# A change to a kernel

A Trainium2 kernel in raw Bass. Each change is traced through the code before it is run; then its result is given, and at the end why.

## The inputs

From the reference program:

~~~python
kernel_name = 'mk_perceiver_d1_seqx_r2_6ea839'
~~~

The reference program's inputs, by name, type and shape:

~~~text
x: float32 [1, 512, 512]
ctx_1024: float32 [1, 8192, 512]
L0_xattn_Wq: float32 [512, 512]
L0_xattn_Wk: float32 [512, 512]
L0_xattn_Wv: float32 [512, 512]
L0_xattn_gru_wi: float32 [1536, 512]
L0_xattn_gru_wh: float32 [1536, 512]
L0_xattn_gru_bi: float32 [1536]
L0_xattn_gru_bh: float32 [1536]
L0_xattn_slot_norm_w: float32 [512]
L0_xattn_input_norm_w: float32 [512]
L0_attn_w_qkv: float32 [1536, 512]
L0_attn_w_out: float32 [512, 512]
L0_attn_q_norm_w: float32 [32]
L0_attn_k_norm_w: float32 [32]
L0_ffn_proj_w: float32 [6, 512]
L0_ffn_anchors: float32 [6, 6]
L0_ffn_routing_temp: float32 []
L0_ffn_w1: float32 [6, 512, 256]
L0_ffn_w2: float32 [6, 256, 512]
~~~

## The kernel

This version passes the check below. Parts that the changes do not touch are left out, as marked.

~~~python
from contextlib import ExitStack
import numpy as np
import concourse.bass as bass
from concourse import mybir
F32 = mybir.dt.float32
F16 = mybir.dt.float16
BF16 = mybir.dt.bfloat16
ALU = mybir.AluOpType
ACT = mybir.ActivationFunctionType
AX = mybir.AxisListType
P = 128
D = 512
C = D // P
K = 512
TT = K // P
# ... lines 16 to 19 left out
ITERS = 3
H = 16
HD = D // H
HG = H // 4
# ... lines 24 to 26 left out
EPS = 1e-6
LN_EPS = 1e-5
# ... lines 29 to 31 left out
S_X = 2.0 ** 10
# ... lines 33 to 52 left out
def slot_kernel(nc, x, ctx, wq, wk, wv, wi_t, wh_u, win_b, small, half, wqkv_t, wout_t, w1_t, w2,
                proj_t, out):
    stack = ExitStack()
    with stack:
        def sb(name, shape, dt=F32):
            return stack.enter_context(nc.sbuf_tensor(name, shape, dt))
        def sem(name):
            return stack.enter_context(nc.semaphore(name))
        pt_dram = nc.dram_tensor("pt_scratch", (NT, P, 2 * C * P), F16, kind="Internal").ap()
        wu_dram = nc.dram_tensor("weight_units", (UNITS, P, 2 * C * P), F16, kind="Internal").ap()
        pn = sb("pn", [P, NT * 2 * D], F16)
        pt = sb("pt", [P, RING, 2, C, P], F16)
        cx = sb("cx", [P, RING, D])
        wr = sb("wr", [P, WRING, 2, C, P], F16)
        h32 = sb("h32", [P, C, K])
        hs = sb("hs", [P, 2, C, K], F16)
        qu = sb("qu", [P, 2, C, K], F16)
        ea = sb("ea", [P, 4, K])
        ah = sb("ah", [P, 2, 2, K], F16)
        acc = sb("acc", [P, K])
        diag = sb("diag", [P, TT, P])
        rb = sb("rb", [P, K])
        sm = sb("sm", [P, SMALL])
# ... lines 76 to 82 stand in the diff
        identb, maskb = bm[:, 0:P], bm[:, P:2 * P]
        def pn_tile(t, part):
            return pn[:, bass.ds(t * (2 * D) + part * D, D)]
        def pn_w(t, part, c):
            return pn[:, bass.ds(t * (2 * D) + part * D + c * P, P)]
# ... lines 88 to 90 left out
        base = NT * D
# ... lines 92 to 101 left out
        wq_s = take(C * D).rearrange("p (c e) -> p c e", c=C)
        wk_s = take(C * D).rearrange("p (c e) -> p c e", c=C)
        wqk = take(C * D).rearrange("p (c e) -> p c e", c=C)
        winb = take(D)
        x_s = take(TT * D).rearrange("p (t d) -> p t d", t=TT)
        assert base >= 4 * D
        wqkv_s = region(0, C * 3 * D).rearrange("p (c e) -> p c e", c=C)
        hw_s = region(0, 12 * K).rearrange("p (q t) -> p q t", q=12)
        wout_s = region(C * 3 * D, C * D).rearrange("p (c e) -> p c e", c=C)
# ... lines 111 to 115 left out
        x1, xn, xnT, q_n, k_n, v_n = vals
# ... lines 117 to 119 left out
        attT = hs[:, :, :, :].bitcast(F32).rearrange("p a c k -> p (a c k)").rearrange("p (h t) -> p h t", h=HG)
        pT = qu[:, :, :, :].bitcast(F32).rearrange("p a c k -> p (a c k)").rearrange("p (s b k) -> p s b k", s=4, b=TT)
        rope_t = wr[:, :, :, :, :].bitcast(F32).rearrange("p s a c k -> p (s a c k)")[:, 0:6 * D].rearrange("p (s d) -> p s d", s=6)
        ps = [stack.enter_context(nc.psum_tensor(f"bank{i}", [P, 512], F32)) for i in range(8)]
# ... lines 124 to 128 left out
        slot_squares = (acc[:, :], rb[:, :], diag[:, :, :].rearrange("p a b -> p (a b)"), ea[:, 3])
        consts_in = sem("consts_in")
        x_in, wqk_in, wv_in, wi_in, wh_in = (sem(n) for n in ("x_in", "wqk_in", "wv_in", "wi_in", "wh_in"))
        ones_set = sem("ones_set")
        vec = sem("vec_step")
        pool_pow = sem("pool_pow")
        ln_stats = sem("ln_stats")
        x_normed = sem("x_normed")
        x_turned = sem("x_turned")
        slots_copied = sem("slots_copied")
        slots_high, slots_low = sem("slots_high"), sem("slots_low")
        wqk_mm, wqk_kept, wqk_sq = sem("wqk_mm"), sem("wqk_kept"), sem("wqk_sq")
# ... lines 141 to 149 left out
        unit_used = sem("unit_used")
# ... lines 151 to 157 left out
        slot_sq = sem("slot_sq")
# ... lines 159 to 171 left out
        tanh_r, tanh_z, tanh_n = sem("tanh_r"), sem("tanh_z"), sem("tanh_n")
        hid_set, n_in_set, h_new = sem("hid_set"), sem("n_in_set"), sem("h_new")
        gru_step = sem("gru_step")
        wqkv_in, x1_in, wout_in, w1_in, w2_in = (sem(n) for n in ("wqkv_in", "x1_in", "wout_in", "w1_in", "w2_in"))
# ... lines 176 to 182 stand in the diff
        o_mm = sem("o_mm")
        z_mm, z_tanh, l_sub, l_exp, w_set, w_turned, wT_kept = (
            sem(n) for n in ("z_mm", "z_tanh", "l_sub", "l_exp", "w_set", "w_turned", "wT_kept"))
        h_mm, h_act, wb_mm, hw_set, y_mm = (sem(n) for n in ("h_mm", "h_act", "wb_mm", "hw_set", "y_mm"))
        steps = [(hg, hh, i) for hg in range(HG) for hh in range(4) for i in range(TT)]
        NS = len(steps)
        LEAD = 3
# ... lines 190 to 195 stand in the diff
        junk = sb("junk", [P, D], F16)
        gb = sb("gb", [P, 3 * C])
        qk_rot = sem("qk_rot")
# ... lines 199 to 202 left out
        def keep_pT(act, n):
# ... lines 204 to 207 left out
            act.activation(pT[:, n % 4].rearrange("p b k -> p (b k)")[:, 0:w], ps[4 + n % 2][:, 0:w], ACT.Copy)\
                .then_inc(p_kept, 1)
        block = stack.enter_context(nc.Block())
        def iterations(eng, body):
            body(0, True)
            with eng.Fori(1, ITERS) as it:
                body(it, False)
        def tiles(eng, body, first=0, last=NG):
            with eng.Fori(first, last) as g:
# ... lines 217 to 220 left out
        def gate_unit(g, j):
            return w_units[:, bass.ds((g * GATE_LANES + j) * GU, GU)]
        def is_first(g):
# ... lines 224 to 235 stand in the diff
            for a in range(C):
                sp.dma_start(w_all[:, a, 0:3], wh_u[:, a]).then_inc(wh_in, 16)
            ctx_v = ctx[0].rearrange("(p t) d -> p (t d)", t=NT)
            def load_ctx(g, j):
                sp.dma_start(cx[:, j, :], ctx_v[:, bass.ds((g * RING + j) * D, D)]).then_inc(ctx_in[j], 16)
            for j in range(RING):
                load_ctx(0, j)
            for u in range(QK_UNITS):
                sp.wait_ge(unit_low, u + 1)
                sp.dma_start(wu_dram[u], wr[:, u].rearrange("p a c e -> p (a c e)")).then_inc(unit_stored[u], 16)
            def load_units(it, first, last):
                for u in range(first, last):
                    if is_first(it) and u < WRING:
                        sp.wait_ge(unit_stored[u], 16 if u < QK_UNITS else 16 * GATE_GROUPS)
                    else:
                        sp.wait_ge(unit_used, it * UNITS + (u - WRING + 1))
# ... lines 252 to 254 left out
            def store_tile(g, j):
                sp.wait_ge(kept, g * RING + j + 1)
                sp.dma_start(pt_dram[bass.ds(g * RING + j, 1)].rearrange("a p n -> p (a n)"),
                             pt[:, j].rearrange("p a c e -> p (a c e)")).then_inc(stored[j], 16)
            def store_unit(g, j):
                sp.wait_ge(unit_low, g * GATE_LANES + (QK_UNITS + j + 1))
                sp.dma_start(wu_dram[bass.ds(g * GATE_LANES + (QK_UNITS + j), 1)].rearrange("a p n -> p (a n)"),
                             wr[:, QK_UNITS + j].rearrange("p a c e -> p (a c e)")).then_inc(unit_stored[QK_UNITS + j], 16)
            def store_and_load(g, j):
                sp.wait_ge(part_low, g * RING + j + 1)
# ... lines 265 to 276 left out
            for s in stored:
                sp.wait_ge(s, 16 * (NG))
            for u in range(QK_UNITS, WRING):
                sp.wait_ge(unit_stored[u], 16 * GATE_GROUPS)
            load_units(0, QK_UNITS, UNITS)
            def load_pt(it, g, j):
                sp.wait_ge(scored, it * NT + (g * RING + (j + 1 - RING)))
                sp.dma_start(pt[:, j].rearrange("p a c e -> p (a c e)"),
                             pt_dram[bass.ds(g * RING + j, 1)].rearrange("a p n -> p (a n)")).then_inc(pt_in[j], 16)
            with sp.Fori(1, ITERS) as it:
                load_units(it, 0, QK_UNITS)
                tiles(sp, lambda g, j: load_pt(it, g, j))
                load_units(it, QK_UNITS, UNITS)
            for i in range(TT):
                sp.wait_ge(y_set, i + 1)
                sp.dma_start(out[0, i * P:(i + 1) * P, :], x1[:, i]).then_inc(out_stored, 16)
            sp.wait_ge(out_stored, 16 * TT)
        @block.gpsimd
        def _(pool):
# ... lines 296 to 302 stand in the diff
            power(st[:, 8:12], st[:, 12:16], 4, pool_pow)
            pool.wait_ge(norm_in, 1)
            power(st[:, 16:17], st[:, 18:19], 1, pool_pow)
# ... lines 306 to 311 stand in the diff
                def row_scale(g, j):
                    pool.wait_ge(row_sq, g * RING + j + 1)
                    pool.tensor_tensor(st[:, 44 + j:45 + j], st[:, 40 + j:41 + j], st[:, 1:2], ALU.add).then_inc(row_ms, 1)
                    pool.wait_ge(row_ms, g * RING + j + 1)
                    power(st[:, 44 + j:45 + j], st[:, 48 + j:49 + j], 1, row_r)
                def add(g, j):
# ... lines 318 to 320 left out
                    pool.tensor_tensor(acc[:, :], acc[:, :], ea[:, 2 + j % 2], ALU.add).then_inc(acc_done, 1)
                def with_scale(g, j):
                    row_scale(*ahead(g, j, LEAD_S))
                    add(g, j)
                if first:
# ... lines 326 to 328 left out
                    for j in range(RING):
                        add(NG - 1, j)
                else:
                    tiles(pool, add)
# ... lines 333 to 338 left out
            pool.wait_ge(updated, ITERS * NT)
            pool.dma_start(x1, x[0].rearrange("(t p) d -> p t d", p=P)).then_inc(x1_in, 16)
            pool.dma_start(wqkv_s, wqkv_t.rearrange("(c p) e -> p c e", p=P)).then_inc(wqkv_in, 16)
            pool.dma_start(wout_s, wout_t.rearrange("(c p) e -> p c e", p=P)).then_inc(wout_in, 16)
            pool.dma_start(w1_s, w1_t.rearrange("(c p) e -> p c e", p=P)).then_inc(w1_in, 16)
            pool.dma_start(w2_s, w2.rearrange("(q p) e -> p q e", p=P)).then_inc(w2_in, 16)
# ... lines 345 to 355 stand in the diff
                act.activation(dst, src, ACT.Copy, scale=scale).then_inc(done, 1)
            act.wait_ge(consts_in, 48)
            act.wait_ge(wqk_kept, C)
            act.activation(ea[:, :, :], wqk, ACT.Square, accum_out=st[:, 20:21]).then_inc(wqk_sq, 1)
            for c in range(C):
                act.wait_ge(x_turned, c + 1)
                act.activation(h32[:, c], ps[c][:, :], ACT.Copy).then_inc(slots_copied, 1)
                act.wait_ge(slots_copied, c + 1)
                split_high(hs[:, 0, c], h32[:, c], S_X, slots_high)
            for n in range(3 * C):
                c, gt = n // 3, n % 3
                act.wait_ge(g_mm, n + 1)
                act.activation(w_all[:, :, G_PLACE[gt], c, :], ps[4 + n % 4][:, :].rearrange("p (a e) -> p a e", a=C),
                               ACT.Copy, scale=sm[:, WIN + c:WIN + c + 1]).then_inc(g_kept, 1)
                act.wait_ge(g_kept, n + 1)
                if n == 0:
                    act.wait_ge(wqk_sq, 1)
# ... lines 373 to 382 left out
                if n == 5:
                    act.wait_ge(scales_set, 1)
                    for u in range(QK_UNITS):
                        split_high(wr[:, u, 0], wqk[:, :, u * P:(u + 1) * P], st[:, 24:25], unit_high)
            def gate_high(g, j):
# ... lines 388 to 391 left out
                act.activation(wr[:, QK_UNITS + j, 0].rearrange("p c e -> p (c e)"), gate_unit(g, j), ACT.Copy,
                               scale=st[:, 26:27]).then_inc(unit_high, 1)
            def square_slots(c):
                act.activation(slot_squares[c], h32[:, c], ACT.Square).then_inc(slot_sq, 1)
            def iteration(it, first):
# ... lines 397 to 403 stand in the diff
                def square(g, j):
                    act.wait_ge(ctx_in[j], 16 * g + 16)
                    act.activation(junk[:, :], cx[:, j, :], ACT.Square, scale=D ** -0.5 / S_X, accum_out=st[:, 40 + j:41 + j]).then_inc(row_sq, 1)
                def keep(g, j):
# ... lines 408 to 410 left out
                    act.activation(pt[:, j].rearrange("p a c e -> p (a c e)"), TP[j % 2][:, :].bitcast(F16), ACT.Copy)\
                        .then_inc(kept, 1)
                def soft(g, j):
                    act.wait_ge(nmaxed, it * NT + g * RING + j + 1)
                    act.activation(ea[:, j % 2], SC[j % 2][:, :], ACT.Exp, bias=st[:, 80 + j % 2:81 + j % 2],
                                   scale=st[:, 25:26], accum_out=st[:, 84 + j % 2:85 + j % 2]).then_inc(exped, 1)
                def high(g, j):
                    act.wait_ge(attn_set, it * NT + g * RING + j + 1)
                    act.activation(ah[:, j % 2, 0], ea[:, 2 + j % 2], ACT.Copy).then_inc(attn_high, 1)
# ... lines 420 to 447 left out
                else:
                    tiles(act, plain)
# ... lines 450 to 455 stand in the diff
                    act.wait_ge(unit_used, unit + 4)
                    if a == 0:
                        act.wait_ge(u_low, C * (it + 1))
                    else:
                        act.wait_ge(h_new, n)
# ... lines 461 to 481 stand in the diff
                act.wait_ge(s_max, n + 1)
                act.activation(ea[:, n % 4, 0:w], ps[n % 4][:, 0:w], ACT.Exp, bias=st[:, 56 + n % 4:57 + n % 4],
# ... lines 484 to 489 left out
            act.activation(rope_t[:, 0, 0:TT * NE], ps[0][:, 0:TT * NE], ACT.Tanh, scale=1 / QUANT_TEMP).then_inc(z_tanh, 1)
            act.wait_ge(l_sub, 1)
            act.activation(rope_t[:, 2, 128:128 + TT * NE], rope_t[:, 2, 64:64 + TT * NE], ACT.Exp).then_inc(l_exp, 1)
# ... lines 493 to 498 left out
        def _(dve):
            count = [0]
            def step(ins):
                count[0] += 1
                ins.then_inc(vec, 1)
# ... lines 504 to 521 stand in the diff
            dve.wait_ge(consts_in, 48)
# ... lines 523 to 529 stand in the diff
            step(dve.tensor_scalar(gb[:, 0:8], gb[:, 0:8], 0.5, None, ALU.mult))
            step(dve.tensor_scalar(gb[:, 8:12], sm[:, BH + 8:BH + 12], 0.5, None, ALU.mult))
            for c in range(C):
                dve.wait_ge(slots_high, c + 1)
                split_low(hs[:, 1, c], h32[:, c], S_X, hs[:, 0, c], slots_low)
            dve.wait_ge(norm_sum, 1)
            dve.tensor_scalar(st[:, 16:17], ps[0][:, 0:1], S_W ** -2, TINY, ALU.mult, ALU.add).then_inc(norm_in, 1)
            dve.wait_ge(pool_pow, 2)
            step(dve.reciprocal(st[:, 22:23], st[:, 18:19]))
            step(dve.tensor_scalar(st[:, 25:26], st[:, 22:23], SCALE * S_W / S_X ** 2, None, ALU.mult))
            step(dve.tensor_scalar(st[:, 28:29], st[:, 25:26], -1.0, None, ALU.mult))
            dve.tensor_copy(st[:, 24:25], st[:, 18:19]).then_inc(scales_set, 1)
            for u in range(QK_UNITS):
                dve.wait_ge(unit_high, u + 1)
                split_low(wr[:, u, 1], wqk[:, :, u * P:(u + 1) * P], st[:, 24:25], wr[:, u, 0], unit_low)
            dve.wait_ge(gate_sq, 4 * C)
            dve.reduce_sum(st[:, 21:22], st[:, 56:56 + 4 * C], AX.X).then_inc(gate_sq_sum, 1)
            dve.wait_ge(norm_sum, 2)
            dve.tensor_scalar(st[:, 17:18], ps[0][:, 8:9], S_W ** -2, TINY, ALU.mult, ALU.add).then_inc(norm_in, 1)
# ... lines 549 to 557 left out
            def iteration(it, first):
                def spread(n):
                    for i in range(TT):
                        dve.tensor_scalar(diag[:, i], ident, st[:, 36 + i:37 + i], None, ALU.mult).then_inc(diag_set, 1)
# ... lines 562 to 565 left out
                dve.tensor_scalar(st[:, 32:36], RED[:, 0:TT], 1 / D, EPS, ALU.mult, ALU.add).then_inc(sum_in, 1)
# ... lines 567 to 571 left out
                for f in range(C):
                    dve.wait_ge(unit_used, it * UNITS + f + 1)
                    dve.scalar_tensor_tensor(ea[:, f], QB[f][:, :], 1 / S_W, rb[:, :], ALU.mult, ALU.mult).then_inc(q_kept, 1)
# ... lines 575 to 577 left out
                def prepare(g, j):
                    t = g * RING + j
                    dve.wait_ge(row_r, t + 1)
                    dve.tensor_scalar(pn_tile(t, 0), cx[:, j], st[:, 48 + j:49 + j], None, ALU.mult).then_inc(part_high, 1)
                    dve.wait_ge(part_high, t + 1)
                    split_low(pn_tile(t, 1), cx[:, j], st[:, 48 + j:49 + j], pn_tile(t, 0), part_low)
                def maximum(g, j):
                    T, b = it * NT + g * RING + j, j % 2
                    dve.wait_ge(scored, T + 1)
                    dve.reduce_max(st[:, 88 + b:89 + b], SC[b][:, :], AX.X).then_inc(maxed, 1)
# ... lines 588 to 590 left out
                def weights(g, j):
                    T, b = it * NT + g * RING + j, j % 2
                    dve.wait_ge(exped, T + 1)
                    dve.reciprocal(st[:, 90 + b:91 + b], st[:, 84 + b:85 + b]).then_inc(recip, 1)
# ... lines 595 to 626 left out
                dve.tensor_scalar(st[:, 32:36], RED[:, 0:TT], EPS * S_A, None, ALU.add).then_inc(gru_step, 1)
                dve.wait_ge(gru_step, 2 * it + 1)
                dve.reciprocal(st[:, 36:40], st[:, 32:36]).then_inc(gru_step, 1)
# ... lines 630 to 633 left out
                    dve.tensor_tensor(qu[:, 1, c], ea[:, c], qu[:, 0, c], ALU.subtract).then_inc(u_low, 1)
                for c in range(C):
                    dve.tensor_tensor(ea[:, c], U[c][:, :], rb[:, :], ALU.mult).then_inc(u_kept, 1)
# ... lines 637 to 642 stand in the diff
                    unit = it * UNITS + QK_UNITS + 6 * a
                    dve.wait_ge(unit_used, unit + 3)
                    dve.wait_ge(tanh_r, n + 1)
                    dve.tensor_scalar(ea[:, 2], A[2][:, :], st[:, 27:28], gb[:, 8 + a:9 + a], ALU.mult, ALU.add).then_inc(hid_set, 1)
# ... lines 647 to 654 stand in the diff
                    dve.wait_ge(tanh_z, n + 1)
# ... lines 656 to 683 stand in the diff
                                  cos, ALU.mult).then_inc(rope_step, 1)
                if n >= 1:
                    dve.wait_ge(qk_rot, n)
                for s in range(2):
                    dve.tensor_tensor(sw[:, :, s], sh[:, :, 1 - s], sn[:, s].unsqueeze(1).to_broadcast([P, H, HD // 2]),
# ... lines 689 to 708 stand in the diff
                if n < 2 * TT:
                    if n >= 2:
                        head_scale(n - 2)
# ... lines 712 to 716 left out
            step(dve.tensor_scalar(st[:, 52:53], sm[:, QW:QW + 1], sm[:, KW:KW + 1], ATT_SCALE, ALU.mult, ALU.mult))
            for n in range(2 * HG):
                dve.wait_ge(qk_turned, n + 1)
                if n < HG:
                    dve.tensor_scalar(qT[:, n], ps[n][:, :], st[:, 52:53], None, ALU.mult).then_inc(qk_kept, 1)
                else:
                    dve.tensor_copy(kT[:, n - HG], ps[n][:, :]).then_inc(qk_kept, 1)
            def s_maximum(n):
                w = (steps[n][2] + 1) * P
                dve.wait_ge(s_mm, n + 1)
                dve.tensor_reduce(st[:, 56 + n % 4:57 + n % 4], ps[n % 4][:, 0:w], AX.X, ALU.max, negate=True).then_inc(s_max, 1)
            def s_normal(n):
                w = (steps[n][2] + 1) * P
                dve.wait_ge(s_exp, n + 1)
                step(dve.reciprocal(st[:, 72 + n % 2:73 + n % 2], st[:, 60 + n % 4:61 + n % 4]))
                dve.tensor_scalar(ea[:, n % 4, 0:w], ea[:, n % 4, 0:w], st[:, 72 + n % 2:73 + n % 2], None, ALU.mult)\
                    .then_inc(p_set, 1)
            def keep_att(hg):
                dve.wait_ge(pv_mm, 16 * hg + 16)
                dve.tensor_copy(attT[:, hg], ps[6 + hg % 2][:, :]).then_inc(att_kept, 1)
            for n in range(NS + 1):
                if n < NS:
                    s_maximum(n)
                if n >= 1:
                    s_normal(n - 1)
# ... lines 742 to 755 stand in the diff
            logit = rope_t[:, 2, 0:TT * NE]
            lg = logit.rearrange("p (t e) -> p t e", t=TT)
            top = rope_t[:, 2, 192:192 + TT]
            gt_, eq_ = (rope_t[:, 3, o:o + TT * NE * NE].rearrange("p (t e d) -> p t e d", t=TT, e=NE) for o in (0, 160))
            rank = rope_t[:, 3, 320:320 + TT * NE]
            shifted = rope_t[:, 2, 64:64 + TT * NE]
            ex = rope_t[:, 2, 128:128 + TT * NE]
            step(dve.tensor_scalar(st[:, 53:54], sm[:, TEMP:TEMP + 1], 0.1, None, ALU.max))
            step(dve.reciprocal(st[:, 54:55], st[:, 53:54]))
            step(dve.tensor_scalar(st[:, 54:55], st[:, 54:55], 0.5, None, ALU.mult))
# ... lines 766 to 769 left out
            step(dve.tensor_tensor(prod, q_r.unsqueeze(2).to_broadcast(full4), anch.unsqueeze(1).to_broadcast(full4), ALU.mult))
# ... lines 771 to 786 left out
            dve.tensor_tensor(shifted.rearrange("p (t e) -> p t e", t=TT), ex.rearrange("p (t e) -> p t e", t=TT),
                              top.unsqueeze(2).to_broadcast([P, TT, NE]), ALU.mult).then_inc(w_set, 1)
            dve.wait_ge(w_turned, 1)
            dve.tensor_copy(rb[0:NE, :], ps[6][0:NE, :]).then_inc(wT_kept, 1)
            for q in range(12):
                dve.wait_ge(h_act, q + 1)
                dve.wait_ge(wb_mm, q // 2 + 1)
                dve.tensor_tensor(hw_s[:, q], ea[:, q % 2], ps[6 + (q // 2) % 2][:, :], ALU.mult).then_inc(hw_set, 1)
            for i in range(TT):
                dve.wait_ge(y_mm, i + 1)
                dve.tensor_tensor(x1[:, i], x1[:, i], ps[i][:, :], ALU.add).then_inc(y_set, 1)
        @block.tensor
        def _(pe):
            def mm(o, w, r, start=True, stop=True, **kw):
# ... lines 801 to 807 stand in the diff
                ins.then_inc(wqk_mm, 1)
            def gate_product(n):
                c, gt = n // 3, n % 3
                if n >= 4:
                    pe.wait_ge(g_kept, n - 3)
                for k in range(C):
                    ins = mm(ps[4 + n % 4][:, :], wv_s[:, k, c * P:(c + 1) * P], wiT[:, k, gt * D:(gt + 1) * D], k == 0, k == C - 1)
# ... lines 815 to 828 left out
            pe.wait_ge(ones_set, 1)
            pe.wait_ge(wqk_sq, 1)
            pe.wait_ge(slots_copied, 1)
            mm(ps[0][:, 0:1], ones[:, :], st[:, 20:21]).then_inc(norm_sum, 1)
# ... lines 833 to 836 left out
            mm(ps[0][:, 8:9], ones[:, :], st[:, 21:22]).then_inc(norm_sum, 1)
            def iteration(it, first):
# ... lines 839 to 849 left out
                def slot_sums(col):
                    for i in range(TT):
                        cs = col(i)
                        for m, src in enumerate(cs):
                            ins = mm(RED[:, i:i + 1], src, ones[:, 0:1], m == 0, m == len(cs) - 1)
                    ins.then_inc(sum_mm, 1)
                def broadcast(n):
                    pe.wait_ge(diag_set, TT * (2 * it + n + 1))
                    mm(BC[:, :], ones[:, :], diag[:, :, :].rearrange("p a b -> p (a b)")).then_inc(bc_mm, 1)
                def slots_ready(c):
                    pe.wait_ge(slots_high, C * it + c + 1)
                    pe.wait_ge(slots_low, C * it + c + 1)
                if first:
                    pe.wait_ge(norm_in, 2)
                else:
                    pe.wait_ge(h_new, C * it - 1)
                for f in range(C):
# ... lines 867 to 878 stand in the diff
                    pe.wait_ge(q_low, C * it + c + 1)
                def turn_tile(g, j):
# ... lines 881 to 887 left out
                def scores(g, j, ready=None):
                    if first:
# ... lines 890 to 943 left out
                for a in range(C):
# ... lines 945 to 947 left out
                    if a >= 2:
                        pe.wait_ge(h_new, n - 1)
                    if a > 0:
                        unit_part(u0, B[0], hs, True, False)
                    else:
                        pe.wait_ge(exped, (it + 1) * NT)
                    unit_part(u0 + 1, B[1], hs, True, False)
                    if a == 0:
                        broadcast(1)
                    unit_part(u0 + 2, B[2], hs, True, True)
                    unit_part(u0 + 3, B[0], qu, False, True, ready=updates_ready if a == 0 else None)
                    if a == 0:
                        pe.wait_ge(bc_kept, 2 * it + 2)
# ... lines 961 to 991 stand in the diff
                src = q_n if n < HG else k_n
                for i in range(TT):
                    ins = turn(ps[n][:, i * P:(i + 1) * P], src[:, i, (n % HG) * P:(n % HG + 1) * P])
                ins.then_inc(qk_turned, 1)
            pe.wait_ge(qk_kept, 2 * HG)
            pe.wait_ge(mask_set, 2)
            pe.wait_ge(identb_set, 1)
            def s_product(n):
                hg, hh, i = steps[n]
                w = (i + 1) * P
                r = slice(HD * hh, HD * hh + HD)
                if n >= 4:
                    pe.wait_ge(s_exp, n - 3)
                mm(ps[n % 4][:, 0:w], qT[r, hg, i * P:(i + 1) * P], kT[r, hg, 0:w], True, False,
                   tile_position=(HD * hh, 0), skip_group_check=True)
                mm(ps[n % 4][:, i * P:w], identb, maskb, False, True, skip_group_check=True).then_inc(s_mm, 1)
# ... lines 1008 to 1015 left out
            def pv(n):
# ... lines 1017 to 1020 left out
                for b in range(i + 1):
                    ins = mm(ps[6 + hg % 2][HD * hh:HD * hh + HD, i * P:(i + 1) * P],
                             v_n[:, b, (4 * hg + hh) * HD:(4 * hg + hh + 1) * HD], pT[:, n % 4, b], b == 0, b == i,
                             tile_position=(0, HD * hh), skip_group_check=True)
# ... lines 1025 to 1032 left out
                if n >= 2:
                    pv(n - 2)
            pe.wait_ge(att_kept, HG)
# ... lines 1036 to 1042 stand in the diff
                for c in range(C):
                    ins = mm(ps[0][:, i * NE:(i + 1) * NE], xnT[:, c, i * P:(i + 1) * P], pj[:, c * NE:(c + 1) * NE], c == 0, c == C - 1)
            ins.then_inc(z_mm, 1)
            pe.wait_ge(w1_in, 16)
            pe.wait_ge(w2_in, 16)
            def hidden(q):
                if q >= 2:
                    pe.wait_ge(h_act, q - 1)
                for c in range(C):
                    ins = mm(ps[4 + q % 2][:, :], w1_s[:, c, q * P:(q + 1) * P], xnT[:, c, :], c == 0, c == C - 1)
                ins.then_inc(h_mm, 1)
            def weight_rows(e):
                if e >= 2:
                    pe.wait_ge(hw_set, 2 * (e - 1))
                mm(ps[6 + e % 2][:, :], pick[:, e], rb[0:NE, :]).then_inc(wb_mm, 1)
# ... lines 1058 to 1098 left out
        rows(L0_ffn_anchors), lower, cos, sin, np.eye(P, dtype=np.float32)], axis=1)
# ... lines 1100 to 1122 left out
~~~

## The check

Each version is built for the chip and then run in the instruction-level simulator with its race detector on. The run must end, and the outputs must be finite and agree with the reference within bounds. A version can fail by a data race, a semaphore race, a deadlock, NaN or inf, wrong values, a read of memory that it has not written, or a refusal by the build. The simulator fills memory that was never written with NaN and refuses most reads of bytes that still belong to an earlier tile. The race detector takes semaphore waits and drains, with what follows from them, as order. Queue order serves between TensorE's matmuls and transposes, except in the row-tile case below; on another engine it does not order a compute instruction's write after an earlier compute instruction's read, whatever the distance. It also counts as data races, when nothing orders them, two engines on one PSUM bank and 32-partition quadrant, reads included; two matmuls from different row tiles of one tiling mode into one bank and quadrant; and two Pool instructions in which different Q7 cores both read or both write the same 16 partitions, the cores being counted from each operand's start partition. A wait on an engine's compute instruction covers its earlier compute instructions. Most reads of SBUF or PSUM bytes last written under another tensor's name are refused, padding included.

## Change 1, to the kernel above

~~~diff
--- before.py
+++ after.py
@@ -76,7 +76,7 @@
         hf = sb("hf", [P, 2 * P], F16)
         bm = sb("bm", [P, 2 * P], BF16)
         ones = sb("ones", [P, P])
-        st = sb("st", [P, 112])
+        st = sb("st", [P, 128])
         pj = sb("pj", [P, C * NE])
         ident = sm[:, IDENT:IDENT + P]
         ident16, zeros16 = hf[:, 0:P], hf[:, P:2 * P]
@@ -176,7 +176,7 @@
         y_set, out_stored = sem("y_set"), sem("out_stored")
         back_turned, x1_set, xn_set, xn_turned, xnT_set = (sem(n) for n in ("back_turned", "x1_set", "xn_set", "xn_turned", "xnT_set"))
         qkv_mm, qkv_kept = sem("qkv_mm"), sem("qkv_kept")
-        rope_sq, head_ms, head_r, qk_set = sem("rope_sq"), sem("head_ms"), sem("head_r"), sem("qk_set")
+        rope_sq, head_rms, qk_set = sem("rope_sq"), sem("head_rms"), sem("qk_set")
         qk_turned, qk_kept = sem("qk_turned"), sem("qk_kept")
         s_mm, s_max, s_exp, p_set, p_turned, p_kept, pv_mm, att_kept = (
             sem(n) for n in ("s_mm", "s_max", "s_exp", "p_set", "p_turned", "p_kept", "pv_mm", "att_kept"))
@@ -190,6 +190,7 @@
         LEAD_T = 3
         LEAD_S = RING
         pick_set = sem("pick_set")
+        winb_in = sem("winb_in")
         head_sum = sem("head_sum")
         mask_set, identb_set = sem("mask_set"), sem("identb_set")
         z_step, rope_step = sem("z_step"), sem("rope_step")
@@ -224,12 +225,12 @@
             return isinstance(g, int) and g == 0
         @block.sync
         def _(sp):
+            sp.dma_start(wq_s, wq.rearrange("(c p) e -> p c e", p=P)).then_inc(wqk_in, 16)
+            sp.dma_start(wk_s, wk.rearrange("(c p) e -> p c e", p=P)).then_inc(wqk_in, 16)
+            sp.dma_start(x_s, x[0].rearrange("(t p) d -> p t d", p=P)).then_inc(x_in, 16)
             sp.dma_start(sm[:, :], small).then_inc(consts_in, 16)
             sp.dma_start(hf[:, :], half).then_inc(consts_in, 16)
-            sp.dma_start(x_s, x[0].rearrange("(t p) d -> p t d", p=P)).then_inc(x_in, 16)
-            sp.dma_start(wq_s, wq.rearrange("(c p) e -> p c e", p=P)).then_inc(wqk_in, 16)
-            sp.dma_start(wk_s, wk.rearrange("(c p) e -> p c e", p=P)).then_inc(wqk_in, 16)
-            sp.dma_start(winb, win_b).then_inc(wqk_in, 16)
+            sp.dma_start(winb, win_b).then_inc(winb_in, 16)
             sp.dma_start(pj[:, :], proj_t).then_inc(consts_in, 16)
             sp.dma_start(wv_s, wv.rearrange("(c p) e -> p c e", p=P)).then_inc(wv_in, 16)
             sp.dma_start(wiT, wi_t.rearrange("(c p) e -> p c e", p=P)).then_inc(wi_in, 16)
@@ -296,7 +297,8 @@
             pool.memset(ones[:, :], 1.0).then_inc(ones_set, 1)
             pool.memset(st[:, 0:1], -0.5).then_inc(ones_set, 1)
             pool.memset(st[:, 1:2], EPS / S_X ** 2).then_inc(ones_set, 1)
-            pool.wait_ge(ones_set, 3)
+            pool.memset(st[:, 2:3], EPS).then_inc(ones_set, 1)
+            pool.wait_ge(ones_set, 4)
             def power(src, dst, n, done):
                 pool.tensor_tensor(dst, src, st[:, 0:1].to_broadcast([P, n]), ALU.pow).then_inc(done, 1)
             pool.wait_ge(ln_stats, 1)
@@ -306,6 +308,12 @@
             pool.wait_ge(norm_in, 2)
             power(st[:, 17:18], st[:, 19:20], 1, pool_pow)
             def iteration(it, first):
+                if first:
+                    pool.wait_ge(slots_copied, C)
+                    pool.wait_ge(wqk_sq, 1)
+                else:
+                    pool.wait_ge(h_new, C * it)
+                pool.tensor_tensor(slot_squares[C - 1], h32[:, C - 1], h32[:, C - 1], ALU.mult).then_inc(slot_sq, 1)
                 pool.wait_ge(sum_in, it + 1)
                 power(st[:, 32:36], st[:, 36:40], 4, factor)
                 pool.memset(acc[:, :], 0.0).then_inc(acc_done, 1)
@@ -345,11 +353,6 @@
             for n in range(2):
                 pool.wait_ge(ln_stats, 2 + n)
                 power(st[:, 8:12], st[:, 12:16], 4, pool_pow)
-                if n == 0:
-                    for i in range(2 * TT):
-                        pool.wait_ge(head_ms, i + 1)
-                        power(rope_t[:, 5, (i % 2) * 64:(i % 2) * 64 + H], rope_t[:, 5, (i % 2) * 64 + 16:(i % 2) * 64 + 16 + H],
-                              H, head_r)
         @block.scalar
         def _(act):
             def split_high(dst, src, scale, done):
@@ -397,7 +400,8 @@
                 if first:
                     for c in range(C):
                         act.wait_ge(slots_copied, c + 1)
-                        square_slots(c)
+                        if c < C - 1:
+                            square_slots(c)
                 for f in range(C):
                     act.wait_ge(q_kept, C * it + f + 1)
                     split_high(qu[:, 0, f], ea[:, f], 1.0, q_high)
@@ -450,6 +454,8 @@
                 for c in range(C):
                     act.wait_ge(u_kept, C * it + c + 1)
                     split_high(qu[:, 0, c], ea[:, c], 1.0, u_high)
+                def high_slots(c):
+                    split_high(hs[:, 0, c], h32[:, c], S_X, slots_high)
                 for a in range(C):
                     n = C * it + a
                     unit = it * UNITS + QK_UNITS + 6 * a
@@ -461,21 +467,32 @@
                     A = GB(a)
                     act.activation(ea[:, 0], A[0][:, :], ACT.Tanh, bias=gb[:, a:a + 1],
                                    scale=st[:, 27:28]).then_inc(tanh_r, 1)
+                    if a == C - 1:
+                        high_slots(0)
+                        high_slots(1)
                     act.wait_ge(n_in_set, n + 1)
                     act.activation(ea[:, 3], ea[:, 2], ACT.Tanh, bias=sm[:, BI + 8 + a:BI + 9 + a]).then_inc(tanh_n, 1)
+                    if a == C - 1:
+                        high_slots(2)
                     act.wait_ge(unit_used, unit + 6)
                     act.activation(ea[:, 1], A[1][:, :], ACT.Tanh, bias=gb[:, C + a:C + a + 1],
                                    scale=st[:, 27:28]).then_inc(tanh_z, 1)
                     if a >= 1:
                         square_slots(a - 1)
-                for c in range(C):
-                    act.wait_ge(h_new, C * it + c + 1)
-                    split_high(hs[:, 0, c], h32[:, c], S_X, slots_high)
-                square_slots(C - 1)
+                act.wait_ge(h_new, C * it + C)
+                high_slots(C - 1)
             iterations(act, iteration)
+            act.wait_ge(ones_set, 4)
             for i in range(2 * TT):
                 act.wait_ge(qk_rot, i + 1)
                 act.activation(rope_t[:, 3 + i % 2], rope_t[:, i % 2], ACT.Square).then_inc(rope_sq, 1)
+                act.wait_ge(head_sum, i + 1)
+                o = (i % 2) * 64
+                act.activation(rope_t[:, 5, o + 16:o + 16 + H], rope_t[:, 5, o:o + H], ACT.Sqrt, scale=1 / HD,
+                               bias=st[:, 2:3]).then_inc(head_rms, 1)
+            for i in range(TT):
+                act.wait_ge(qkv_mm, 2 * TT + i + 1)
+                act.activation(v_n[:, i], ps[i][:, :], ACT.Copy).then_inc(qkv_kept, 1)
             for n in range(NS):
                 _, _, i = steps[n]
                 w = (i + 1) * P
@@ -504,18 +521,22 @@
                 dve.wait_ge(vec, count[0])
             def split_low(dst, src, scale, high, done):
                 dve.scalar_tensor_tensor(dst, src, scale, high, ALU.mult, ALU.subtract).then_inc(done, 1)
-            def layer_norm(src, dst, n, done):
+            def post(ins):
+                count[0] += 1
+                ins.then_inc(vec, 1)
+            def layer_norm(src, dst, n, done, make=None):
                 for i in range(TT):
-                    step(dve.bn_stats(st[:, 96:102], src[:, i]))
-                    step(dve.bn_aggr(st[:, 102:104], st[:, 96:102]))
-                    step(dve.tensor_copy(st[:, 4 + i:5 + i], st[:, 102:103]))
-                    ins = dve.tensor_scalar(st[:, 8 + i:9 + i], st[:, 103:104], LN_EPS, None, ALU.add)
-                    if i < TT - 1:
-                        step(ins)
-                ins.then_inc(ln_stats, 1)
+                    if make is not None:
+                        make(i)
+                    post(dve.bn_stats(st[:, 96 + 6 * i:102 + 6 * i], src[:, i]))
+                dve.wait_ge(vec, count[0])
+                for i in range(TT):
+                    post(dve.bn_aggr(st[:, 120 + 2 * i:122 + 2 * i], st[:, 96 + 6 * i:102 + 6 * i]))
+                dve.wait_ge(vec, count[0])
+                dve.tensor_scalar(st[:, 8:12], st[:, 121:128:2], LN_EPS, None, ALU.add).then_inc(ln_stats, 1)
                 dve.wait_ge(pool_pow, n)
                 for i in range(TT):
-                    dve.tensor_scalar(dst[:, i], src[:, i], st[:, 4 + i:5 + i], st[:, 12 + i:13 + i],
+                    dve.tensor_scalar(dst[:, i], src[:, i], st[:, 120 + 2 * i:121 + 2 * i], st[:, 12 + i:13 + i],
                                       ALU.subtract, ALU.mult).then_inc(done, 1)
             dve.wait_ge(x_in, 16)
             layer_norm(x_s, x_s, 1, x_normed)
@@ -523,7 +544,7 @@
             dve.tensor_copy(identb, ident).then_inc(identb_set, 1)
             for c in range(C):
                 dve.wait_ge(wqk_mm, c + 1)
-                dve.wait_ge(wqk_in, 48)
+                dve.wait_ge(winb_in, 16)
                 dve.scalar_tensor_tensor(wqk[:, c], ps[c][:, :], sm[:, WSLOT + c:WSLOT + c + 1], winb,
                                          ALU.mult, ALU.mult).then_inc(wqk_kept, 1)
             step(dve.tensor_tensor(gb[:, 0:8], sm[:, BI:BI + 8], sm[:, BH:BH + 8], ALU.add))
@@ -637,6 +658,9 @@
                     if c >= 1:
                         update_low(c - 1)
                 update_low(C - 1)
+                def low_slots(c):
+                    dve.wait_ge(slots_high, C * (it + 1) + c + 1)
+                    split_low(hs[:, 1, c], h32[:, c], S_X, hs[:, 0, c], slots_low)
                 for a in range(C):
                     n = C * it + a
                     A = GB(a)
@@ -647,8 +671,13 @@
                     dve.wait_ge(hid_set, 2 * n + 1)
                     dve.scalar_tensor_tensor(ea[:, 2], ea[:, 0], 1.0, ea[:, 2], ALU.add, ALU.mult).then_inc(hid_set, 1)
                     dve.wait_ge(hid_set, 2 * n + 2)
+                    if a == C - 1:
+                        low_slots(0)
+                        low_slots(1)
                     dve.wait_ge(unit_used, unit + 5)
                     dve.scalar_tensor_tensor(ea[:, 2], A[3][:, :], st[:, 29:30], ea[:, 2], ALU.mult, ALU.add).then_inc(n_in_set, 1)
+                    if a == C - 1:
+                        low_slots(2)
                     dve.wait_ge(tanh_n, n + 1)
                     dve.tensor_tensor(ea[:, 2], h32[:, a], ea[:, 3], ALU.subtract).then_inc(z_step, 1)
                     dve.wait_ge(z_step, 2 * n + 1)
@@ -656,28 +685,26 @@
                     dve.scalar_tensor_tensor(ea[:, 2], ea[:, 1], 1.0, ea[:, 2], ALU.add, ALU.mult).then_inc(z_step, 1)
                     dve.wait_ge(z_step, 2 * n + 2)
                     dve.scalar_tensor_tensor(h32[:, a], ea[:, 2], 0.5, ea[:, 3], ALU.mult, ALU.add).then_inc(h_new, 1)
-                for c in range(C):
-                    dve.wait_ge(slots_high, C * (it + 1) + c + 1)
-                    split_low(hs[:, 1, c], h32[:, c], S_X, hs[:, 0, c], slots_low)
+                low_slots(C - 1)
             iterations(dve, iteration)
             dve.wait_ge(x1_in, 16)
-            for i in range(TT):
+            def add_slots(i):
                 dve.wait_ge(back_turned, i + 1)
-                dve.tensor_tensor(x1[:, i], x1[:, i], ps[i][:, :], ALU.add).then_inc(x1_set, 1)
-            dve.wait_ge(x1_set, TT)
-            layer_norm(x1, xn, 4, xn_set)
+                dve.tensor_tensor(x1[:, i], x1[:, i], ps[4 + i][:, :], ALU.add).then_inc(x1_set, 1)
+                dve.wait_ge(x1_set, i + 1)
+            layer_norm(x1, xn, 4, xn_set, add_slots)
             for c in range(C):
                 dve.wait_ge(xn_turned, c + 1)
-                dve.tensor_copy(xnT[:, c], ps[4 + c][:, :]).then_inc(xnT_set, 1)
+                dve.tensor_copy(xnT[:, c], ps[c][:, :]).then_inc(xnT_set, 1)
             def rotate(n):
                 i, w = n // 2, n % 2
-                src = ps[(3 * i + w) % 8][:, :]
+                src = ps[n][:, :]
                 cos = sm[:, COS + i * HD:COS + (i + 1) * HD].unsqueeze(1).to_broadcast([P, H, HD])
                 sn = sm[:, SIN + i * HD:SIN + (i + 1) * HD].rearrange("p (s d) -> p s d", s=2)
                 sh = src.rearrange("p (h s d) -> p h s d", h=H, s=2)
                 sw = rope_t[:, 2].rearrange("p (h s d) -> p h s d", h=H, s=2)
                 rot = rope_t[:, n % 2]
-                dve.wait_ge(qkv_mm, 3 * i + w + 1)
+                dve.wait_ge(qkv_mm, n + 1)
                 if n >= 2:
                     dve.wait_ge(qk_set, n - 1)
                 dve.tensor_tensor(rot.rearrange("p (h d) -> p h d", h=H), src.rearrange("p (h d) -> p h d", h=H),
@@ -689,20 +716,15 @@
                                       ALU.mult).then_inc(rope_step, 1)
                 dve.wait_ge(rope_step, 3 * n + 3)
                 dve.tensor_tensor(rot, rot, rope_t[:, 2], ALU.add).then_inc(qk_rot, 1)
-                if w == 1:
-                    dve.wait_ge(qkv_mm, 3 * i + 3)
-                    dve.tensor_copy(v_n[:, i], ps[(3 * i + 2) % 8][:, :]).then_inc(qkv_kept, 1)
             def head_norm(n):
-                dst, o = (q_n, k_n)[n % 2][:, n // 2], (n % 2) * 64
-                ms, r = rope_t[:, 5, o:o + H], rope_t[:, 5, o + 16:o + 16 + H]
                 dve.wait_ge(rope_sq, n + 1)
-                dve.reduce_sum(ms, rope_t[:, 3 + n % 2].rearrange("p (h d) -> p h d", h=H), AX.X).then_inc(head_sum, 1)
-                dve.wait_ge(head_sum, n + 1)
-                dve.tensor_scalar(ms, ms, 1 / HD, EPS, ALU.mult, ALU.add).then_inc(head_ms, 1)
+                dve.reduce_sum(rope_t[:, 5, (n % 2) * 64:(n % 2) * 64 + H],
+                               rope_t[:, 3 + n % 2].rearrange("p (h d) -> p h d", h=H), AX.X).then_inc(head_sum, 1)
             def head_scale(n):
                 dst, o = (q_n, k_n)[n % 2][:, n // 2], (n % 2) * 64
-                r = rope_t[:, 5, o + 16:o + 16 + H]
-                dve.wait_ge(head_r, n + 1)
+                rms, r = rope_t[:, 5, o + 16:o + 16 + H], rope_t[:, 5, o + 32:o + 32 + H]
+                dve.wait_ge(head_rms, n + 1)
+                step(dve.reciprocal(r, rms))
                 dve.tensor_tensor(dst.rearrange("p (h d) -> p h d", h=H), rope_t[:, n % 2].rearrange("p (h d) -> p h d", h=H),
                                   r.unsqueeze(2).to_broadcast([P, H, HD]), ALU.mult).then_inc(qk_set, 1)
             for n in range(2 * TT + 1):
@@ -742,14 +764,14 @@
                 if n >= 24 and (n - 24) % 16 == 0:
                     keep_att((n - 24) // 16)
             keep_att(HG - 1)
-            for i in range(TT):
+            def add_attention(i):
                 dve.wait_ge(o_mm, i + 1)
-                dve.tensor_tensor(x1[:, i], x1[:, i], ps[i][:, :], ALU.add).then_inc(x1_set, 1)
-            dve.wait_ge(x1_set, 2 * TT)
-            layer_norm(x1, xn, 5, xn_set)
+                dve.tensor_tensor(x1[:, i], x1[:, i], ps[4 + i][:, :], ALU.add).then_inc(x1_set, 1)
+                dve.wait_ge(x1_set, TT + i + 1)
+            layer_norm(x1, xn, 5, xn_set, add_attention)
             for c in range(C):
                 dve.wait_ge(xn_turned, C + c + 1)
-                dve.tensor_copy(xnT[:, c], ps[4 + c][:, :]).then_inc(xnT_set, 1)
+                dve.tensor_copy(xnT[:, c], ps[c][:, :]).then_inc(xnT_set, 1)
             dve.tensor_copy(pick, ident[0:NE, 0:NE].unsqueeze(2).to_broadcast([NE, NE, P])).then_inc(pick_set, 1)
             q_r = rope_t[:, 0, 0:TT * NE].rearrange("p (t d) -> p t d", t=TT)
             prod = rope_t[:, 1, 0:TT * NE * NE].rearrange("p (t e d) -> p t e d", t=TT, e=NE)
@@ -801,7 +823,7 @@
                 return pe.matmul(o, w, r, start=start, stop=stop, **kw)
             def turn(o, i):
                 return pe.transpose(o, i, ident)
-            pe.wait_ge(wqk_in, 48)
+            pe.wait_ge(wqk_in, 32)
             for c in range(C):
                 for k in range(C):
                     ins = mm(ps[c][:, :], wq_s[:, k, c * P:(c + 1) * P], wk_s[:, k, :], k == 0, k == C - 1)
@@ -867,12 +889,11 @@
                     if f == C - 1 and not first:
                         pe.wait_ge(tanh_r, C * it)
                     unit_part(f, QB[f], hs, True, False, range(C - 1), slots_ready if f == 0 else None)
+                pe.wait_ge(slot_sq, C * (it + 1))
+                slot_sums(lambda i: [sq[:, i * P:(i + 1) * P] for sq in slot_squares])
                 slots_ready(C - 1)
                 for f in range(C):
                     unit_part(f, QB[f], hs, False, True, range(C - 1, C))
-                    if f == 1:
-                        pe.wait_ge(slot_sq, C * (it + 1))
-                        slot_sums(lambda i: [sq[:, i * P:(i + 1) * P] for sq in slot_squares])
                 broadcast(0)
                 def queries_ready(c):
                     pe.wait_ge(q_high, C * it + c + 1)
@@ -961,31 +982,29 @@
                     unit_part(u0 + 4, B[3], qu, True, True)
                     unit_part(u0 + 5, B[1], qu, False, True)
             iterations(pe, iteration)
-            pe.wait_ge(h_new, C * ITERS)
-            for i in range(TT):
-                for c in range(C):
-                    ins = turn(ps[i][:, c * P:(c + 1) * P], h32[:, c, i * P:(i + 1) * P])
-                ins.then_inc(back_turned, 1)
+            for c in range(C):
+                pe.wait_ge(h_new, C * (ITERS - 1) + c + 1)
+                for i in range(TT):
+                    ins = turn(ps[4 + i][:, c * P:(c + 1) * P], h32[:, c, i * P:(i + 1) * P])
+                    if c == C - 1:
+                        ins.then_inc(back_turned, 1)
             def turn_xn(n):
                 pe.wait_ge(xn_set, TT * (n + 1))
                 for c in range(C):
                     for i in range(TT):
-                        ins = turn(ps[4 + c][:, i * P:(i + 1) * P], xn[:, i, c * P:(c + 1) * P])
+                        ins = turn(ps[c][:, i * P:(i + 1) * P], xn[:, i, c * P:(c + 1) * P])
                     ins.then_inc(xn_turned, 1)
                 pe.wait_ge(xnT_set, C * (n + 1))
             turn_xn(0)
             pe.wait_ge(wqkv_in, 16)
-            for i in range(TT):
-                for w in range(3):
-                    n = 3 * i + w
-                    if n >= 8:
-                        m = n - 8
-                        pe.wait_ge(qk_set, 2 * (m // 3) + min(m % 3 + 1, 2))
-                        if m % 3 == 2:
-                            pe.wait_ge(qkv_kept, m // 3 + 1)
-                    for c in range(C):
-                        ins = mm(ps[n % 8][:, :], xnT[:, c, i * P:(i + 1) * P], wqkv_s[:, c, w * D:(w + 1) * D], c == 0, c == C - 1)
-                    ins.then_inc(qkv_mm, 1)
+            for n, (i, w) in enumerate([(i, w) for i in range(TT) for w in range(2)] + [(i, 2) for i in range(TT)]):
+                if n >= 2 * TT:
+                    pe.wait_ge(qk_rot, n - 2 * TT + 1)
+                elif n < C:
+                    pe.wait_ge(xnT_set, C)
+                for c in range(C):
+                    ins = mm(ps[n % 8][:, :], xnT[:, c, i * P:(i + 1) * P], wqkv_s[:, c, w * D:(w + 1) * D], c == 0, c == C - 1)
+                ins.then_inc(qkv_mm, 1)
             pe.wait_ge(qk_set, 2 * TT)
             pe.wait_ge(qkv_kept, TT)
             for n in range(2 * HG):
@@ -1036,7 +1055,7 @@
             pe.wait_ge(wout_in, 16)
             for i in range(TT):
                 for g in range(HG):
-                    ins = mm(ps[i][:, :], attT[:, g, i * P:(i + 1) * P], wout_s[:, g, :], g == 0, g == HG - 1)
+                    ins = mm(ps[4 + i][:, :], attT[:, g, i * P:(i + 1) * P], wout_s[:, g, :], g == 0, g == HG - 1)
                 ins.then_inc(o_mm, 1)
             turn_xn(1)
             for i in range(TT):
~~~

### Trace

1. Hunks in order.
- `st` widens from 112 to 128 columns.
- `head_ms`/`head_r` become `head_rms`; `winb_in` is added. The sync loads are reordered, and `wqk_in` now totals 32.
- Pool: a fourth `ones_set` memset writes `st[:, 2:3]`. A square of `h32[:, 3]` into `ea[:, 3]` increments `slot_sq`. The per-head powers go.
- ACT: three squares per iteration, high slots issued inside the `a == 3` step, a Sqrt for the head RMS, and the `v_n` copies.
- DVE: `layer_norm` uses columns 96..127 with `post`; low slots go inside the `a == 3` step. The x1 adds read `ps[4 + i]` and xnT reads `ps[c]`; `head_scale` gains a reciprocal.
- PE: `wqk_in` 32; slot sums move earlier. Back turns go into `ps[4 + i]` with per-c waits, xn turns into `ps[c]`. QKV order and waits change, and the output product goes into `ps[4 + i]`.

2. Loads. wq and wk give 16 each, so `pe.wait_ge(wqk_in, 32)` is the full total of both DMAs. winb has its own semaphore, and DVE waits `winb_in` 16 before reading it. The DMA page asks for the full count, and this is one. The wait in front of PE's first use of `ident` lies in lines left out.

3. `layer_norm` indices. bn_stats for i=0..3 writes 96:102, 102:108, 108:114, 114:120. bn_aggr writes 120:122 up to 126:128. `121:128:2` picks 121, 123, 125, 127: four variances into `st[:, 8:12]`. Each stage is followed by `dve.wait_ge(vec, count[0])`. Could the second norm overwrite means that the first still reads? Its start follows x_normed/xn_set through PE and back to DVE, so the reads are ordered. With `make`, `dve.wait_ge(x1_set, i + 1)` stands before bn_stats reads x1[:, i]. The second attention norm waits `TT + i + 1`, i.e. 5..8. Sound.

4. Pool square. First iteration: `slots_copied` 4 orders the read of h32, and `wqk_sq` 1 orders ACT's write over all of ea. Later: `h_new >= 4*it` follows DVE's last read of `ea[:, 3]` and the write of h32[:, 3]. Both inputs and the output are SBUF fp32, legal for Pool.
Can the two incrementers of `slot_sq` confuse a wait? PE waits 4, 8, 12. Before 4 there exist only 3 from ACT and 1 from Pool. The next three from ACT come in the GRU, which needs PE to have passed the wait. Each threshold therefore needs every increment. No semaphore race.

5. Earlier slot sums. RED was already written with QB[2] and QB[3] open and QB[0], QB[1] unread, so it is not a QB bank if those values were right. Its former readers in the preceding GRU are behind Pool's `h_new` 4*it. The diag and rb squares are read before `sum_mm`, and DVE's diag writes follow that. Closed.

6. High slots at a=3. ACT has waited `unit_used, unit + 4`, which covers u0..u0+3. The hs operands are in u0, u0+1, u0+2 only, so overwriting hs is ordered. The `h_new, n` wait gives h32[:, 0..2]. Counts: slots_high begins at 4, so iteration 0 gives 5..8, and `low_slots(c)` waits 4+c+1. DVE's low 0 and 1 come before n_in_set and ACT's high 0 and 1 before its wait on it; low 2 needs high 2, which needs n_in_set, already issued. No cycle. QB of the next iteration stands behind `h_new, C*it - 1` and, for f=3, behind `tanh_r, C*it`; the bank map is in lines left out.

7. Back turns. What orders the banks? The old code waited `h_new, C*ITERS` = 12 before any turn. Now, for c=0, `pe.wait_ge(h_new, 9)`, then four transposes write ps[4], ps[5], ps[6], ps[7]. The value 9 means only the a=0 step of the last iteration is done. PE's last earlier GRU wait is `if a >= 2: pe.wait_ge(h_new, n - 1)`; with n = 4*it + a as on ACT and DVE, at a=3 it is 10. So a=0 and a=1 are finished and nothing more is known.

8. Who holds the banks? Each GRU step uses four, B[0]..B[3]. Step a waits for step a-2 to end, and step 1 shows no wait for step 0, so adjacent steps must be on different sets. Four and four fill all eight banks. Steps 2 and 3 of the last iteration together therefore hold ps[0..7], and ps[4..7] belong to one or both.
- If step 2 has ps[4..7]: its readers are ACT tanh_r and tanh_z on A[0], A[1] and DVE on A[2], A[3]. They are known finished only at `h_new` 11. The c=0 transposes wait 9 and c=1 waits 10; 11 comes only at c=2.
- If step 3 has them: its reads finish only at 12, reached at c=3.
- A mixed assignment meets one case or the other.

9. Could something else order them? PE's a=3 operand hs was written before the iteration's GRU, and qu is gated by u_high/u_low. The weight units come from SP loads gated by `unit_used`, which PE itself increments. None follows ACT's or DVE's reads of step 2. The `h_new` waits are the only return path, and they are too low. The PSUM page says that TensorE writing against a ScalarE or VectorE read in one bank and quadrant collides, and the transposes write all four quadrants. The accesses are unordered, and unread gate sums in columns 0:128 can be overwritten too. The GB definition and the three lines at the head of PE's a loop are left out; the count of banks carries the argument.

10. Remaining places. QKV: n=0..7 use ps[0..7], n=8..11 reuse ps[0..3] after `qk_rot` 1..4, and rotate's PSUM reads precede qk_rot. ACT copies v from ps[i] after `qkv_mm` 9..12, and PE waits `qkv_kept` 4 before reusing them. ACT's Sqrt waits `head_sum, i + 1` and reads EPS after `ones_set` 4; columns o+32..o+47 stay within 112 of slot 5. The printed DVE order gives each head_sum before the head_rms it awaits. The output product in ps[4..7] follows `att_kept` 4. These hold.

11. Weighing. The back turns into ps[4 + i] at h_new 9 and 10 are unordered against the GRU gate reads on every schedule, for a detector that goes by waits. Damaged values would be a later symptom. The residual doubt is the unprinted bank map and PE's `n`. The forecast is a data race on PSUM.

Verdict before the run: it fails with a data race (chance of passing: 14 in 100).

### Result

The version failed with a data race.

~~~text
PsumBankConflict: PSUM bank conflict (core 0): PE WRITE(bank4) and the earlier Activation READ(bank4) both use PSUM bank 4, partitions 0-31, and nothing orders them: the earlier instruction is Activation instruction #652 and engine PE is only synchronized with Activation instructions through #648.
Prior Instruction I-1226 : ACT Activation wait:S[unit_used]>=R[Activation_tmp_1223] out=[dt.float32@ea_set+512:[[2048, 128], [1, 512]]] in=[dt.float32@bank4_set:[[512, 128], [1, 512]], dt.float32@gb_set+6:[[12, 128], [1, 1]], dt.float32@st_set+27:[[128, 128], [1, 1]], 0] func=ActivationFunctionType.Tanh  update:S[tanh_z]++1
Current Instruction I-5319 :  PE Matmult wait:S[h_new]>=9 out=[dt.float32@bank4_set:[[512, 128], [1, 128]]] in=[dt.float32@sm_set+363:[[491, 128], [1, 128]], dt.float32@h32_set:[[2048, 128], [1, 128]]] start_tensor_calc=True stop_tensor_calc=True is_transpose=True tile_size=(128, 128) tile_position=(0, 0) 
~~~

## Trying a fix

Steps 7 to 9 found it. PE's `bank4` transpose with `h_new` >= 9 meets the `tanh_z` read whose bias `gb_set+6` is `C + a` at a = 2. That read is Activation #652; PE is ordered only through #648. The early turns need `h_new` 11.

~~~diff
--- before.py
+++ after.py
@@ -984,5 +984,5 @@
             iterations(pe, iteration)
             for c in range(C):
-                pe.wait_ge(h_new, C * (ITERS - 1) + c + 1)
+                pe.wait_ge(h_new, C * (ITERS - 1) + max(c + 1, C - 1))
                 for i in range(TT):
                     ins = turn(ps[4 + i][:, c * P:(c + 1) * P], h32[:, c, i * P:(i + 1) * P])
~~~

The waits become 11, 11, 11 and 12. DVE reaches 11 only after `tanh_z` of a = 2 and its own reads of that step, so every bank of step 2 is free, and three column groups still turn before step 3 ends. The risk is the unprinted `GB`: step 3 likely holds `ps[0..3]`, since adjacent steps use opposite sets, but a mixed set would race again at 11. The new waits add no cycle. Chance of passing: 84 in 100.

The patched version passed the check.

The run confirms that 11 before the first three column blocks and 12 before the last order every access the checker sees; the patched version was not run on a chip. The patch cures the fault. It gives up the turns at `h_new` 9 and 10, while three column blocks may still be turned before step 3 ends. That step 3 holds `ps[0..3]` was a guess at the left-out `GB`; the pass fits it.

## Why change 1 failed

The deciding rule, in both the message and the Trainium skill's page on PSUM, is that a TensorE write and a ScalarE read of one bank and quadrant must be ordered. Before the change, `pe.wait_ge(h_new, C * ITERS)` stood before every turn and ordered all gate reads. By that page an overlap on a chip raises a collision and returns wrong data. A chip is exposed to harm; not run.

The trace in hindsight. The forecast was right. Steps 7 to 9 decided it, and they hold. Step 10 says "The printed DVE order" of `head_norm` calls that are not printed. Step 7 took PE's `n` from ACT and DVE, since its definition on PE is left out. Steps 8 and 9 rested on a count of banks because `GB` is left out; the message settles their first case for bank 4. The patched version's pass at 11 fits step 3 using the other four banks. Steps 5 and 6 leaned on unprinted `QB` and `RED` places, step 2 on an unprinted wait and step 10 on the unprinted calls; the pass after only this repair clears these together for the checker, and none was tested alone. The trace named no second fault.

To carry over. When a single wait before a block of PSUM writes is split into lower per-chunk waits and the target banks move, check for every target bank that the first chunk to write it is ordered after the last ScalarE and VectorE access to it, by its threshold or by another wait, and that each chunk is ordered after the data it reads.
